# A change to a kernel

A Trainium2 kernel in raw Bass. Each change is traced through the code before it is run; then its result is given, and at the end why.

## The inputs

The reference program's inputs, by name, type and shape:

~~~text
x: float32 [4, 1024, 256]
ctx_1024: float32 [4, 77, 256]
mask_BxSxS2_bk1: bool [4, 1024, 77]
L0_attn_W_kv_down: float32 [256, 128]
L0_attn_W_k_up: float32 [128, 256]
L0_attn_W_v_up: float32 [128, 256]
L0_attn_W_q: float32 [256, 256]
L0_attn_W_q_rope: float32 [256, 32]
L0_attn_W_k_rope: float32 [128, 32]
L0_attn_W_o: float32 [256, 256]
L0_xattn_q_w: float32 [256, 256]
L0_xattn_q_b: float32 [256]
L0_xattn_k_w: float32 [256, 256]
L0_xattn_k_b: float32 [256]
L0_xattn_v_w: float32 [256, 256]
L0_xattn_v_b: float32 [256]
L0_ffn_Wr: float32 [8, 256]
L0_ffn_w1: float32 [8, 256, 512]
L0_ffn_w3: float32 [8, 256, 512]
L0_ffn_w2: float32 [8, 512, 256]
~~~

## The kernel

This version passes the check below. Parts that the changes do not touch are left out, as marked.

~~~python
from contextlib import ExitStack
import numpy as np
import concourse.bass as bass
from concourse import mybir
F32 = mybir.dt.float32
F32R = mybir.dt.float32r
BF16 = mybir.dt.bfloat16
U32 = mybir.dt.uint32
U8 = mybir.dt.uint8
ALU = mybir.AluOpType
ACT = mybir.ActivationFunctionType
AX = mybir.AxisListType
P = 128
B, T, D = 4, 1024, 256
NT = T // P
NH, HD, DR, DC = 16, 16, 32, 128
NS, NSP = 77, 96
E = 8
HG = 4
NG = NH // HG
F = 512
NB = 2 * B * T // P + E
CAP = B * T + P
ROWS = E * CAP + E * P
W_ROW = D + 2
KROWS = 2 * (HD + DR)
ATT_SCALE = 1.0 / float(np.sqrt(HD + DR))
# ... lines 28 to 44 left out
N_PV = len(S2_STEPS)
class Steps:
    def __init__(self, eng, sem, base, per):
        self.eng, self.sem, self.base, self.per, self.n = eng, sem, base, per, 0
# ... lines 49 to 52 left out
def layer(nc, x, ctxT, mask, w_all, kwT, qw, vwT, qb, kb, vb, wrT, w1, w3, w2, ident, causal_q, causal_k, before,
          numbers, filling, rope, out):
    ctx = ExitStack()
    with ctx:
        top = [16512]
        def at(name, shape, dt, offset=None):
            size = int(np.prod(shape[1:])) * mybir.dt.size(dt)
            if offset is None:
                offset = top[0]
                top[0] += (size + 63) // 64 * 64
            return nc.alloc_sbuf_tensor_at(name, shape, dt, offset=offset)
        def region(size):
            top[0] += size
            return top[0] - size
        def sem(name):
            return ctx.enter_context(nc.semaphore(name))
        idf = at("idf", [P, P], F32)
        cst_b = at("cst_b", [P, 3, P], BF16)
        idb, mask_q, mask_k = cst_b[:, 0, :], cst_b[:, 1, :], cst_b[:, 2, :]
        mark = at("mark", [P, 1], F32)
        nhalf = at("nhalf", [P, NT], F32)
# ... lines 74 to 76 left out
        kept = top[0]
# ... lines 78 to 91 left out
        xTh = at("xTh", [P, 2, T], F32R, r2)
        xTl = at("xTl", [P, 2, T], F32R, r2 + 8192)
        oT = at("oT", [P, NG, T], F32, r2)
        r1 = region(32768)
# ... lines 96 to 102 stand in the diff
        kbs = at("kbs", [KROWS, HG, T], F32R, kbs_at)
        rt = at("rt", [DR, 3, HALF], F32, kbs_at)
        att = at("att", [P, NT, D], F32, qs_at)
        x1 = at("x1", [P, NT, D], F32, qs_at + 8192)
        x1T = at("x1T", [P, 2, NT, P], F32, qs_at + 16384)
        xr = at("xr", [P, NT, D], F32, qs_at + 24576)
        x2T = at("x2T", [P, 2, NT, P], F32, qs_at)
        sc = at("sc", [P, NT, NS], F32, kbs_at)
        keep = at("keep", [P, NT, NS], F32, kbs_at + 2496)
# ... lines 112 to 117 stand in the diff
        ids = at("ids", [P, NT], F32)
        picks = at("picks", [P, NT, 2], F32)
        bef = at("bef", [P, P], F32)
# ... lines 121 to 135 left out
        lg = at("lg", [P, 3, NT, E], F32)
# ... lines 137 to 147 left out
        qb_b = at("qb_b", [P, 2, P], F32, qs_at + 11328)
        vb_b = at("vb_b", [P, D], F32, qs_at + 12352)
        ps = ctx.enter_context(nc.psum_tensor("ps", [P, 8, 512], F32))
        scr_q = nc.dram_tensor("scr_q", [B, 2, D, T], F32)
# ... lines 152 to 158 stand in the diff
        s_xm, s_xm_read = sem("xm_ready"), sem("xm_read")
        with nc.Block() as block:
            @block.sync
            def _(sp):
                sp.dma_start(w_in[:, :], w_all).then_inc(s_w, 16)
                sp.dma_start(idf[:, :], ident).then_inc(s_c, 16)
                sp.dma_start(cst_f[:, 0, :], causal_q).then_inc(s_c, 16)
                sp.dma_start(cst_f[:, 1, :], causal_k).then_inc(s_c, 16)
                sp.dma_start(cs[:, :], rope).then_inc(s_c, 16)
                sp.dma_start(bef[:, :], before).then_inc(s_c, 16)
# ... lines 169 to 175 stand in the diff
            def _(act):
                act.dma_start(cxT[:, :, :], ctxT.rearrange("(c p) n -> p c n", p=P)).then_inc(s_cx, 16)
                act.dma_start(kw_s[:, :, :], kwT.rearrange("(c p) n -> p c n", p=P)).then_inc(s_cx, 16)
                act.dma_start(qw_s[:, :, :], qw.rearrange("(c p) n -> p c n", p=P)).then_inc(s_cx, 16)
                act.dma_start(vw_s[:, :, :], vwT.rearrange("(c p) n -> p c n", p=P)).then_inc(s_cx, 16)
                act.dma_start(bias_s[:, 0:2], qb).then_inc(s_cx, 16)
                act.dma_start(bias_s[:, 2:4], kb).then_inc(s_cx, 16)
                act.dma_start(vb_b[:, :], vb.rearrange("(o n) -> o n", o=1).to_broadcast([P, D])).then_inc(s_cx, 16)
                act.wait_ge(s_w, 16)
# ... lines 185 to 190 stand in the diff
                pool.memset(vaug[:, :, :, HD:HD + 1], 1.0).then_inc(s_init, 1)
                pool.memset(px[:, :, :], 0.0).then_inc(s_init, 1)
                pool.memset(one[:, :], 1.0).then_inc(s_init, 1)
                pool.memset(taken[:, :], 0.0).then_inc(s_init, 1)
                pool.memset(nhalf[:, :], -0.5).then_inc(s_init, 1)
                pool.wait_ge(s_init, 8)
                pool.memset(kas[KROWS:KROWS + 1, :, :, :].bitcast(F32), 1.0).then_inc(s_init, 1)
            @block.vector
            def _(dve):
                dve.memset(ps[:, 6:8, :], 0.0).then_inc(s_wl, 1)
                dve.wait_ge(s_c, 144)
                dve.tensor_copy(cst_b[:, 0, :], idf[:, :]).then_inc(s_wl, 1)
                dve.tensor_copy(cst_b[:, 1:3, :], cst_f[:, :, :]).then_inc(s_wl, 1)
                dve.wait_ge(s_cx, 112)
                for c in range(2):
                    dve.tensor_copy(qb_b[:, c, :], bias_s[:, c:c + 1].to_broadcast([P, P])).then_inc(s_qbb, 1)
                dve.wait_ge(s_wh, 1)
                dve.tensor_tensor(wl[:, :], w_in[:, :], wh[:, :].bitcast(F32), ALU.subtract).then_inc(s_wl, 1)
                dve.wait_ge(s_init, 9)
                for c in range(2):
                    dve.wait_ge(s_xk, c + 1)
                    dve.tensor_scalar(kxT[:, c, :], ps[:, c, 0:B * NS], bias_s[:, 2 + c:3 + c], None,
                                      ALU.add).then_inc(s_xk_read, 1)
                for b in range(B):
                    dve.wait_ge(s_xk, 3 + b)
                    dve.tensor_tensor(vall[0:NS, b, :], ps[0:NS, 2 + b, 0:D], vb_b[0:NS, :],
                                      ALU.add).then_inc(s_xm_read, 1)
                for c in range(2):
                    dve.wait_ge(s_xm, c + 1)
                    dve.tensor_copy(m_all[:, c, :, 0:NS],
                                    ps[:, c, 0:B * NS].rearrange("p (b n) -> p b n", b=B)).then_inc(s_xm_read, 1)
                dve.wait_ge(s_xm, 3)
                dve.tensor_copy(brow[:, :, 0:NS],
                                ps[:, 2, 0:B * NS].rearrange("p (b n) -> p b n", b=B)).then_inc(s_xm_read, 1)
            @block.tensor
            def _(pe):
                pe.wait_ge(s_cx, 112)
                for c in range(2):
                    for m in range(2):
                        ins = pe.matmul(ps[:, c, 0:B * NS], kw_s[:, m, c * P:(c + 1) * P], cxT[:, m, :],
                                        start=m == 0, stop=m == 1)
                    ins.then_inc(s_xk, 1)
                for b in range(B):
                    for m in range(2):
                        ins = pe.matmul(ps[0:NS, 2 + b, 0:D], cxT[:, m, b * NS:(b + 1) * NS], vw_s[:, m, :],
                                        start=m == 0, stop=m == 1)
                    ins.then_inc(s_xk, 1)
                pe.wait_ge(s_xk_read, 2)
                for c in range(2):
                    for q in range(2):
                        ins = pe.matmul(ps[:, c, 0:B * NS], qw_s[:, q, c * P:(c + 1) * P], kxT[:, q, :],
                                        start=q == 0, stop=q == 1)
                    ins.then_inc(s_xm, 1)
                pe.wait_ge(s_qbb, 2)
                pe.wait_ge(s_xm_read, 1)
                for q in range(2):
                    ins = pe.matmul(ps[:, 2, 0:B * NS], qb_b[:, q, :], kxT[:, q, :], start=q == 0, stop=q == 1)
                ins.then_inc(s_xm, 1)
        s_x = sem("x_loaded")
# ... lines 250 to 256 left out
        s_s2, s_exp, s_pv = sem("scores_ready"), sem("probs_ready"), sem("probs_used")
# ... lines 258 to 273 left out
        s_left = sem("rows_left")
        s_cr, s_slot = sem("counts_read"), sem("slots_ready")
        s_dve = sem("dve_step")
        DVE_STEPS = 4 * 2 + 1 + NT + 5 + 9 + 4 + 1 + 1 + 4 + 1
        def s1_at(g, n):
# ... lines 279 to 290 stand in the diff
                    pool.dma_start(xa[:, :, :], x[bass.ds((b + 1) % B, 1)].rearrange("o (t p) d -> p (o t) d", p=P)).then_inc(s_x, 16)
                    pool.wait_ge(s_ve2, b + 1)
                    pool.tensor_tensor(rstd[:, 1, :], ve[:, 1, :], nhalf[:, :], ALU.pow).then_inc(s_pow2, 1)
# ... lines 294 to 305 stand in the diff
                    p, cols = g % 2, slice(h * HALF, (h + 1) * HALF)
                    for scr, dst, parts in ((scr_q, qs, (0, 1)), (scr_k, kas, (0, 0))):
                        for r, part in enumerate(parts):
                            src = scr[bass.ds(b, 1), part, g * HG * HD:(g + 1) * HG * HD, cols]
# ... lines 310 to 317 left out
                def place_rope(dst, part, sem_):
# ... lines 319 to 325 left out
                with sp.Fori(0, B) as b:
# ... lines 327 to 334 left out
                    sp.wait_ge(s_left, b + 1)
# ... lines 336 to 347 left out
                    for g in range(NG):
                        sp.wait_ge(s_s1r, b * NG * N_S1 + s1_at(g + 1, 0))
                        sp.dma_start(qs[KROWS:KROWS + 1, g % 2, :, :].bitcast(F32),
                                     nmaxT[:, :].bitcast(F32)).then_inc(s_mx, 16)
                        if g >= 1:
                            for h in range(2):
                                sp.wait_ge(s_s2, (b * NG + g - 1) * N_S2 + (8 * HG if h == 0 else N_S2))
                                load_klow(b, g, h)
                                if g + 1 < NG:
                                    load_heads(b, g + 1, h)
# ... lines 358 to 363 stand in the diff
                    for n, (a, w) in enumerate(terms):
                        ins = pe.matmul(outp, a, w, start=first and n == 0, stop=last and n == len(terms) - 1)
# ... lines 366 to 370 left out
                def s1_unit(b, g, n):
                    slot = (s1_at(g, n) % 2) * 2
                    if s1_at(g, n) >= 2:
                        pe.wait_ge(s_s1r, b * NG * N_S1 + s1_at(g, n) - 1)
# ... lines 375 to 402 left out
                def pv_step(b, g, u):
# ... lines 404 to 408 left out
                    last = S2_STEPS.index((3, 0)) if c == 0 else N_PV - 1
# ... lines 410 to 414 left out
                with pe.Fori(0, B) as b:
                    freed = {"v": (s_vc, 4), "qr": (s_rr, 4), "kr": (s_rr, 4)}
                    pe.wait_ge(s_x, b * 16 + 16)
                    for u, (name, c, h) in enumerate(PROJ):
# ... lines 419 to 428 left out
                        elif name == "ckv":
                            pe.wait_ge(s_pl, b * N_SPLIT + 2 * (h + 1))
                            terms = []
# ... lines 432 to 434 left out
                        elif name == "q":
                            terms = []
# ... lines 437 to 442 left out
                        elif name == "qr":
                            terms = []
# ... lines 445 to 467 left out
                    for g in range(NG):
                        pe.wait_ge(s_mx, (b * NG + g + 1) * 16)
                        klow_here(g, 0)
                        done = 0
# ... lines 472 to 489 left out
                    for t in range(NT + 1):
# ... lines 491 to 496 left out
                        if t >= 1:
# ... lines 498 to 507 left out
                            terms = []
# ... lines 509 to 542 left out
                    for hf in range(2):
                        pe.wait_ge(s_t8r, b * NT + 4 * hf + 4)
# ... lines 545 to 549 left out
                    pe.wait_ge(s_oh, b + 1)
                    picked = oh[:, 2, :, :].rearrange("p t e -> p (t e)")
# ... lines 552 to 557 stand in the diff
                    def high(unit, dst):
                        act.wait_ge(s_pr, b * N_PROJ + unit + 1)
                        act.activation(dst, ring(unit), ACT.Copy).then_inc(s_ph, 1)
                    for u, (name, c, h) in enumerate(PROJ):
# ... lines 562 to 571 left out
                        elif name == "v":
                            act.wait_ge(s_pr, b * N_PROJ + u + 1)
                            act.activation(vaug[:, 2 * h:2 * h + 2, :, 0:HD],
                                           ring(u).rearrange("p (t h d) -> p t h d", t=2, h=NH), ACT.Copy).then_inc(s_vc, 1)
                    for g in range(NG):
                        for u, (j, c) in enumerate(S2_STEPS):
# ... lines 578 to 580 left out
                            for h in range(HG):
                                n = g * N_S2 + u * HG + h
                                act.wait_ge(s_s2, b * NG * N_S2 + n + 1)
                                act.activation(pT[:, u % 3, h, 0:n_q], ps[:, 4 + n % 2, 0:n_q], ACT.Exp,
                                               scale=ATT_SCALE).then_inc(s_exp, 1)
                        act.wait_ge(s_pv, (b * NG + g + 1) * N_PV)
                        act.activation(oT[:, g, :], ps[:, 6:8, :].rearrange("p c n -> p (c n)"), ACT.Copy).then_inc(s_oT, 1)
                    for t in range(NT):
# ... lines 589 to 591 left out
                        act.activation(atth[:, t % 2, :, :], ps[:, 2 + t % 2, 0:D].rearrange("p (c n) -> p c n", c=2),
                                       ACT.Copy).then_inc(s_t2h, 1)
                    def copies(ready, dst, done_sem):
                        for t in range(NT):
                            act.wait_ge(ready, b * NT + t + 1)
                            act.activation(dst[:, :, t, :], ps[:, t % 2, 0:D].rearrange("p (c n) -> p c n", c=2),
                                           ACT.Copy).then_inc(done_sem, 1)
                    copies(s_t4, x1T, s_t4r)
                    act.wait_ge(s_sh, b + 1)
                    act.activation(px[:, :, 0:NS], sc[:, :, :], ACT.Exp, scale=X_SCALE).then_inc(s_xe, 1)
                    for hf in range(2):
                        act.wait_ge(s_t6, b * 2 + hf + 1)
                        act.activation(pxT[:, 4 * hf:4 * hf + 4, :],
                                       ps[0:NSP, 4 + hf, :].rearrange("p (t n) -> p t n", t=4), ACT.Copy).then_inc(s_t6r, 1)
                    copies(s_t8, x2T, s_t8r)
                    act.wait_ge(s_le, b + 1)
# ... lines 608 to 613 stand in the diff
                    step = Steps(dve, s_dve, b, DVE_STEPS)
                    def low(s, unit, dst, high_):
                        dve.wait_ge(s_ph, b * N_SPLIT + s + 1)
                        dve.tensor_tensor(dst, ring(unit), high_.bitcast(F32), ALU.subtract).then_inc(s_pl, 1)
                    for u, (name, c, h) in enumerate(PROJ):
# ... lines 619 to 626 left out
                        elif name in ("qr", "kr"):
                            o, part = ring(u), 0 if name == "qr" else 2
# ... lines 629 to 632 left out
                            dve.wait_ge(s_rr, b * 4 + (part + h + 1))
# ... lines 634 to 709 left out
                    for t in range(NT):
                        dve.wait_ge(s_t7, b * NT + t + 1)
                        dve.scalar_tensor_tensor(x2[:, t, 0:D], ps[:, 6 + t % 2, 0:D], sx[:, 2, t:t + 1], x1[:, t, :],
                                                 ALU.mult, ALU.add).then_inc(s_t7r, 1)
# ... lines 714 to 716 left out
                    for hf in range(2):
                        dve.wait_ge(s_t9, b * 2 + hf + 1)
# ... lines 719 to 723 left out
                    dve.tensor_tensor(lg[:, 0, :, :], lg[:, 0, :, :],
                                      sl[:, 0, :].rearrange("p (t o) -> p t o", o=1).to_broadcast([P, NT, E]),
                                      ALU.subtract).then_inc(s_le, 1)
                    dve.wait_ge(s_lex, b + 1)
# ... lines 728 to 737 stand in the diff
                        return ins
                    def best(t):
                        return dve.max(top8[:, t, :], lg[:, 2, t, :])
# ... lines 741 to 757 left out
                    for k, rows in enumerate((x2, x2b)):
                        dve.tensor_tensor(rows[:, :, D:D + 1], top8[:, :, k:k + 1], g_of, ALU.mult)
                        dve.tensor_scalar(rows[:, :, D + 1], ids[:, :], float(k * B * T), None, ALU.add).then_inc(s_meta, 1)
# ... lines 761 to 776 left out
                    step(dve.tensor_tensor(pos[:, :, :], pos[:, :, :],
                                           exp_at[:, :].rearrange("p (o e) -> p o e", o=1).to_broadcast([P, NT, E]), ALU.add))
                    for k in range(2):
                        step(dve.tensor_tensor(sel[:, k, :, :], pos[:, :, :], oh[:, k, :, :], ALU.mult))
                        step(dve.tensor_reduce(slf[:, k, :], sel[:, k, :, :], AX.X, ALU.add))
# ... lines 782 to 902 stand in the diff
                    ins.then_inc(s_rstep, 1)
                    dve.wait_ge(s_rstep, n_step[0])
                dve.tensor_copy(cnti[:, 2, :], taken[:, :]).then_inc(s_took, 1)
# ... lines 906 to 914 left out
                step(dve.tensor_tensor(own[:, 2, :], num[:, :], own[:, 1, :], ALU.subtract))
                step(dve.tensor_scalar(own[:, 3, :], own[:, 2, :], float(P), None, ALU.mult))
                step(dve.tensor_scalar(own[:, 4, :], own[:, 0, :], float(CAP), None, ALU.mult))
# ... lines 918 to 928 stand in the diff
                    dve.tensor_tensor(xbl[:, p, :, :], ps[:, p, 0:D].rearrange("p (c n) -> p c n", c=2),
                                      xbh[:, p, :, :].bitcast(F32), ALU.subtract).then_inc(s_xl, 1)
                def gate(n, d, uses):
                    p = d % 2
                    dve.wait_ge(s_si, n + 1)
                    dve.wait_ge(s_h3, n + 1)
                    if over(n, 1):
                        dve.wait_ge(s_ht, n - 1)
                    dve.tensor_tensor(hid[:, p, :], ps[:, 4 + p, :], sil[:, p, :], ALU.mult).then_inc(s_hd, 1)
                    if over(n, 3):
                        dve.wait_ge(s_ys[d], uses * 16)
                    dve.tensor_copy(gb[:, d, :], xb[:, d, D:D + 1])
                    dve.tensor_copy(ib[:, d, :], xb[:, d, D + 1:D + 2]).then_inc(s_mt, 1)
                def y_out(n, d):
                    dve.wait_ge(s_y, n + 1)
                    dve.wait_ge(s_mt, n + 1)
                    dve.wait_ge(s_xhf, n + 1)
                    dve.scalar_tensor_tensor(yb[:, d, :], ps[:, 7, 0:D], gb[:, d, :], xhf[:, d % 2, :],
                                             ALU.mult, ALU.add).then_inc(s_yc, 1)
                def block_steps(n, d, uses):
                    if not last(n):
                        low(n + 1, (d + 1) % 2)
                    gate(n, d, uses)
                    if over(n, 0):
                        y_out(n - 1, (d - 1) % DEEP)
# ... lines 954 to 956 left out
                def shift(q):
                    dve.wait_ge(s_zp, q + 1)
                    dve.scalar_tensor_tensor(zbi[:, q, :], zmv[:, q, :, 0], -1.0, zrs[:, q, :],
                                             ALU.mult, ALU.mult).then_inc(s_zb, 1)
                for q in range(NQ):
                    dve.wait_ge(s_z[q], 16)
                    dve.wait_ge(s_z2[q], 16)
                    dve.tensor_tensor(z[:, q, :, :], z[:, q, :, :], z2[:, q, :, :], ALU.add).then_inc(s_za, 1)
                    dve.wait_ge(s_za, q + 1)
                    for t in range(QT):
                        dve.bn_stats(zst[:, q, t, :], z[:, q, t, :]).then_inc(s_zst, 1)
                    for t in range(QT):
                        dve.wait_ge(s_zst, q * QT + t + 1)
                        dve.bn_aggr(zmv[:, q, t, :], zst[:, q, t, :]).then_inc(s_zag, 1)
                    dve.wait_ge(s_zag, (q + 1) * QT)
                    dve.tensor_scalar(zve[:, q, :], zmv[:, q, :, 1], EPS, None, ALU.add).then_inc(s_zv, 1)
# ... lines 973 to 1063 stand in the diff
    c, s = np.cos(ang).astype(np.float32).T, np.sin(ang).astype(np.float32).T
    return np.ascontiguousarray(np.concatenate([c, c, -s, s], 0))
def chunks(w):
    return np.concatenate([w[i:i + P] for i in range(0, w.shape[0], P)], 1)
def kernel(**inputs):
# ... lines 1069 to 1075 left out
    filling = np.zeros((2 * E * P, W_ROW), np.float32)
# ... lines 1077 to 1097 left out
~~~

## The check

Each version is built for the chip and then run in the instruction-level simulator with its race detector on. The run must end, and the outputs must be finite and agree with the reference within bounds. A version can fail by a data race, a semaphore race, a deadlock, NaN or inf, wrong values, a read of memory that it has not written, or a refusal by the build. The simulator fills memory that was never written with NaN and refuses most reads of bytes that still belong to an earlier tile. The race detector takes semaphore waits and drains, with what follows from them, as order. Queue order serves between TensorE's matmuls and transposes, except in the row-tile case below; on another engine it does not order a compute instruction's write after an earlier compute instruction's read, whatever the distance. It also counts as data races, when nothing orders them, two engines on one PSUM bank and 32-partition quadrant, reads included; two matmuls from different row tiles of one tiling mode into one bank and quadrant; and two Pool instructions in which different Q7 cores both read or both write the same 16 partitions, the cores being counted from each operand's start partition. A wait on an engine's compute instruction covers its earlier compute instructions. Most reads of SBUF or PSUM bytes last written under another tensor's name are refused, padding included.

## Change 1, to the kernel above

~~~diff
--- before.py
+++ after.py
@@ -96,7 +96,8 @@
         stg = at("stg", [P, 4, 2, HALF], F32R, r1)
         rs = at("rs", [DR, 4, T], F32R, r1 + 16384)
         pT = at("pT", [P, 3, HG, HALF], F32, r1)
-        kas = at("kas", [KROWS + 1, 2, HG, T], F32R)
+        kas_at = region(32768)
+        kas = at("kas", [KROWS + 1, 2, HG, T], F32R, kas_at)
         qs_at = region(32768)
         qs = at("qs", [KROWS + 1, 2, HG, T], F32R, qs_at)
         kbs_at = region(16384)
@@ -112,6 +113,7 @@
         neg = at("neg", [P, NT, NS], F32, kbs_at + 2 * 2496)
         mk = at("mk", [P, NT, NS], U8, kbs_at + 3 * 2496)
         pxT = at("pxT", [NSP, NT, P], F32, kbs_at + 3 * 2496 + 640)
+        after_kbs = top[0]
         px = at("px", [P, NT, NSP], F32)
         x2 = at("x2", [P, NT, W_ROW], F32)
         x2b = at("x2b", [P, NT, W_ROW], F32, qs_at + 16384)
@@ -152,7 +154,7 @@
         scr_k = nc.dram_tensor("scr_k", [B, 2, D, T], F32)
         sums = nc.dram_tensor("sums", [2 * B * T + 2 * E * P, D], F32)
         xs = nc.dram_tensor("xs", [ROWS, W_ROW], F32)
-        s_spare, s_sc = sem("spare_rows_set"), sem("rows_sorted")
+        s_sc = sem("rows_sorted")
         s_w, s_cx, s_c = sem("w_loaded"), sem("ctx_loaded"), sem("consts_loaded")
         s_wh, s_wl, s_init = sem("w_high_done"), sem("w_low_done"), sem("init_done")
         s_qbb, s_xk, s_xk_read = sem("qb_spread"), sem("xk_ready"), sem("xk_read")
@@ -169,7 +171,6 @@
                 sp.dma_start(num[:, :], numbers[:, 0:NB]).then_inc(s_c, 16)
                 sp.dma_start(exp_at[:, :], numbers[:, NB:NB + E]).then_inc(s_c, 16)
                 sp.dma_start(ids[:, :], numbers[:, NB + E:]).then_inc(s_c, 16)
-                sp.dma_start(xs[E * CAP:ROWS], filling[E * P:]).then_inc(s_spare, 16)
                 sp.wait_ge(s_init, 1)
                 sp.dma_start(wr[:, :, 0:E], wrT.rearrange("(c p) e -> p c e", p=P)).then_inc(s_c, 16)
             @block.scalar
@@ -185,6 +186,7 @@
                 act.activation(wh[:, :], w_in[:, :], ACT.Copy).then_inc(s_wh, 1)
             @block.gpsimd
             def _(pool):
+                pool.dma_start(xs[E * CAP:ROWS], filling[E * P:]).then_inc(s_sc, 16)
                 pool.memset(wr[:, :, :], 0.0).then_inc(s_init, 1)
                 pool.memset(m_all[:, :, :, :], 0.0).then_inc(s_init, 1)
                 pool.memset(vall[:, :, :], 0.0).then_inc(s_init, 1)
@@ -279,12 +281,76 @@
             return g * N_S1 + n
         def ring(i):
             return ps[:, i % RING, :]
+        DEEP = 4
+        assert r1 - kept >= 4 * 2 * E * 2 * F and kas_at == r1 + 32768 and qs_at == r1 + 65536
+        w13h = at("w13h", [P, E, 2, 2, F], F32R, kept)
+        w13l = at("w13l", [P, E, 2, 2, F], F32R, r1)
+        w2s = at("w2s", [P, E, F // P, D], F32, qs_at)
+        top[0] = kbs_at
+        xb = at("xb", [P, DEEP, W_ROW], F32)
+        cmp_ = at("cmp_", [P, 2, NB, E], F32, top[0])
+        own = at("own", [P, 5, NB], F32, top[0] + 2 * NB * E * 4)
+        sil = at("sil", [P, 2, F], F32)
+        hid = at("hid", [P, 2, F], F32)
+        cnt = at("cnt", [P, 3, E], F32)
+        cnti = at("cnti", [P, 3, E], mybir.dt.int32)
+        owner = at("owner", [P, NB], U32)
+        first = at("first", [P, NB], U32)
+        xbh = at("xbh", [P, 2, 2, P], F32R)
+        assert top[0] <= after_kbs
+        top[0] = after_kbs
+        xbl = at("xbl", [P, 2, 2, P], F32R)
+        hidT = at("hidT", [P, 2, F // P, P], F32)
+        yb = at("yb", [P, DEEP, D], F32)
+        xhf = at("xhf", [P, 2, D], F32)
+        gb = at("gb", [P, DEEP, 1], F32)
+        ib = at("ib", [P, DEEP, 1], U32)
+        NQ, QT = 8, B * NT // 8
+        z = at("z", [P, NQ, QT, D], F32, kept)
+        z2 = at("z2", [P, NQ, QT, D], F32, kept + 35840)
+        zbi = at("zbi", [P, NQ, QT], F32, kept + 34816)
+        zst = at("zst", [P, NQ, QT, 6], F32, kept + 32768)
+        zmv = at("zmv", [P, NQ, QT, 2], F32, kept + 33792)
+        zve = at("zve", [P, NQ, QT], F32, kept + 34304)
+        zrs = at("zrs", [P, NQ, QT], F32, kept + 34560)
+        s_rstep = sem("block_list_step")
+        s_took, s_own = sem("counts_whole"), sem("owners_ready")
+        s_pad = sem("fillings_placed")
+        s_wst, s_wsh, s_wsl = [sem(f"w13_loaded{n}") for n in range(2 * E)], sem("w13_high"), sem("w_expert_low")
+        s_w2 = sem("w2_loaded")
+        s_xb = [sem(f"block_rows{d}") for d in range(DEEP)]
+        s_xt, s_xh, s_xl = sem("blockT_ready"), sem("blockT_high"), sem("blockT_low")
+        s_h1, s_h3, s_si, s_hd = sem("h1_ready"), sem("h3_ready"), sem("silu_ready"), sem("hidden_ready")
+        s_ht, s_hc, s_mt = sem("hiddenT_ready"), sem("hiddenT_copied"), sem("block_gates_kept")
+        s_xhf = sem("half_x2_ready")
+        s_y, s_yc = sem("block_y_ready"), sem("block_y_gated")
+        s_ys = [sem(f"block_y_sent{d}") for d in range(DEEP)]
+        s_z = [sem(f"sums_loaded{q}") for q in range(NQ)]
+        s_z2 = [sem(f"second_sums_loaded{q}") for q in range(NQ)]
+        s_za, s_zb = sem("sums_added"), sem("shift3_ready")
+        s_zst, s_zag, s_zv, s_zp, s_zn = sem("stats3"), sem("mean_var3"), sem("var3_ready"), sem("rstd3_ready"), sem("out_normed")
+        s_out = sem("out_saved")
+        def over(n, k):
+            return n > k if isinstance(n, int) else True
+        def last(n):
+            return isinstance(n, int) and n == NB - 1
+        def over_blocks(eng, steps):
+            for n in range(3):
+                steps(n, n, 0)
+            with eng.Fori(0, (NB - DEEP) // DEEP) as m:
+                for k in range(3, 3 + DEEP):
+                    steps(DEEP * m + k, k % DEEP, m + k // DEEP)
+            steps(NB - 1, DEEP - 1, NB // DEEP - 1)
+        def row0(eng, n):
+            return eng.value_load(first[0:1, n:n + 1] if isinstance(n, int) else first[0:1, bass.ds(n, 1)],
+                                  min_val=0, max_val=ROWS - P)
         with nc.Block() as block:
             @block.gpsimd
             def _(pool):
                 pool.dma_start(xa[:, :, :], x[0].rearrange("(t p) d -> p t d", p=P)).then_inc(s_x, 16)
                 with pool.Fori(0, B) as b:
-                    pool.memset(mark[:, :], 0.0).then_inc(s_left, 1)
+                    pool.wait_ge(s_sc, b * 2 * NT * 16 + 16)
+                    pool.tensor_tensor(mark[:, :], nhalf[:, 0:1], nhalf[:, 0:1], ALU.mult).then_inc(s_left, 1)
                     pool.wait_ge(s_ve1, b + 1)
                     pool.tensor_tensor(rstd[:, 0, :], ve[:, 0, :], nhalf[:, :], ALU.pow).then_inc(s_pow1, 1)
                     pool.wait_ge(s_pr, b * N_PROJ + 4)
@@ -294,12 +360,21 @@
                     pool.wait_ge(s_meta, b * 2 + 2)
                     pool.wait_ge(s_x2b, b + 1)
                     pool.wait_ge(s_slot, b * 2 + 2)
+                    pool.wait_ge(s_init, 10)
                     for t in range(NT):
                         for k, rows in enumerate((x2, x2b)):
                             pool.indirect_dma_start(
                                 out=xs[:, :], out_offset=bass.IndirectOffsetOnAxis(slots[:, k, t:t + 1], 0),
                                 in_=rows[:, t, :], in_offset=None).then_inc(s_sc, 16)
-                    pool.wait_ge(s_sc, (b + 1) * 2 * NT * 16)
+                def send(n, d, uses):
+                    pool.wait_ge(s_yc, n + 1)
+                    pool.wait_ge(s_own, 1)
+                    pool.indirect_dma_start(out=sums[:, :], out_offset=bass.IndirectOffsetOnAxis(ib[:, d, :], 0),
+                                            in_=yb[:, d, :], in_offset=None).then_inc(s_ys[d], 16)
+                over_blocks(pool, send)
+                for q in range(NQ):
+                    pool.wait_ge(s_zv, q + 1)
+                    pool.tensor_tensor(zrs[:, q, :], zve[:, q, :], nhalf[:, 0:QT], ALU.pow).then_inc(s_zp, 1)
             @block.sync
             def _(sp):
                 def load_heads(b, g, h):
@@ -358,6 +433,45 @@
                     sp.wait_ge(s_s2, (b + 1) * NG * N_S2)
                     sp.dma_start(xr[:, :, :], x[bass.ds(b, 1)].rearrange("o (t p) d -> p (o t) d", p=P)).then_inc(s_xr, 16)
                     sp.dma_start(mk[:, :, :], mask[bass.ds(b, 1)].rearrange("o (t p) n -> p (o t) n", p=P)).then_inc(s_mk, 16)
+                for e in range(E):
+                    if e == 0:
+                        sp.wait_ge(s_pv, B * NG * N_PV)
+                    for k, w in enumerate((w1, w3)):
+                        sp.dma_start(w13l[:, e, k, :, :].bitcast(F32), w[e].rearrange("(c p) f -> p c f", p=P)
+                                     ).then_inc(s_wst[2 * e + k], 16)
+                sp.wait_ge(s_took, 1)
+                for e in range(E):
+                    n_e = sp.value_load(cnti[0:1, 2, e:e + 1].bitcast(U32), min_val=0, max_val=B * T)
+                    sp.dma_start(xs[bass.ds(n_e + e * CAP, P)], filling[e * P:(e + 1) * P]).then_inc(s_pad, 16)
+                sp.wait_ge(s_own, 1)
+                sp.wait_ge(s_pad, 16 * E)
+                sp.wait_ge(s_sc, B * 2 * NT * 16 + 16)
+                def fetch(n, d):
+                    if over(n, 3):
+                        sp.wait_ge(s_xt, n - 3)
+                        sp.wait_ge(s_mt, n - 3)
+                        sp.wait_ge(s_xhf, n - 3)
+                    sp.wait_ge(s_own, 1)
+                    sp.dma_start(xb[:, d, :], xs[bass.ds(row0(sp, n), P)]).then_inc(s_xb[d], 16)
+                for n in range(DEEP):
+                    fetch(n, n)
+                for e in range(E):
+                    sp.dma_start(w2s[:, e, :, :], w2[e].rearrange("(c p) d -> p c d", p=P)).then_inc(s_w2, 16)
+                with sp.Fori(1, NB // DEEP) as m:
+                    for d in range(DEEP):
+                        fetch(DEEP * m + d, d)
+                for d in range(DEEP):
+                    sp.wait_ge(s_ys[d], NB // DEEP * 16)
+                sp.wait_ge(s_y, NB)
+                for q in range(NQ):
+                    sp.dma_start(z[:, q, :, :], sums[q * QT * P:(q + 1) * QT * P].rearrange("(t p) d -> p t d", p=P)
+                                 ).then_inc(s_z[q], 16)
+                for q in range(NQ):
+                    sp.wait_ge(s_zn, (q + 1) * QT)
+                    t0 = q * QT
+                    sp.dma_start(out[t0 // NT, t0 % NT * P:(t0 % NT + QT) * P].rearrange("(t p) d -> p t d", p=P),
+                                 z[:, q, :, :]).then_inc(s_out, 16)
+                sp.wait_ge(s_out, NQ * 16)
             @block.tensor
             def _(pe):
                 def products(outp, terms, last=True, first=True):
@@ -552,6 +666,50 @@
                     pe.matmul(ps[:, 4, 0:NT * E], bef[:, :], picked, start=True, stop=True)
                     pe.matmul(ps[:, 5, 0:NT * E], one[:, :], picked, start=True, stop=True).then_inc(s_cnt, 1)
                     pe.wait_ge(s_cr, b * 2 + 2)
+                pe.wait_ge(s_own, 1)
+                def turn_rows(n, d, uses):
+                    p = d % 2
+                    pe.wait_ge(s_xb[d], (uses + 1) * 16)
+                    for c in range(2):
+                        ins = pe.transpose(ps[:, p, c * P:(c + 1) * P], xb[:, d, c * P:(c + 1) * P], idf[:, :])
+                    ins.then_inc(s_xt, 1)
+                def expert(n):
+                    return pe.value_load(owner[0:1, n:n + 1] if isinstance(n, int) else owner[0:1, bass.ds(n, 1)],
+                                         min_val=0, max_val=E - 1)
+                def wide(w, e, *at_):
+                    return w[(slice(None), bass.ds(e, 1)) + at_ + (slice(None),)].rearrange("p o f -> p (o f)")
+                def y_block(n, p, e):
+                    pe.wait_ge(s_hc, n + 1)
+                    if over(n, 0):
+                        pe.wait_ge(s_yc, n)
+                    else:
+                        pe.wait_ge(s_w2, E * 16)
+                    for c in range(F // P):
+                        ins = pe.matmul(ps[:, 7, 0:D], hidT[:, p, c, :], wide(w2s, e, c), start=c == 0, stop=c == F // P - 1)
+                    ins.then_inc(s_y, 1)
+                def block_steps(n, d, uses):
+                    p = d % 2
+                    e = expert(n)
+                    if not last(n):
+                        turn_rows(n + 1, (d + 1) % DEEP, uses + (d + 1) // DEEP)
+                    pe.wait_ge(s_wsl, 2 * e + 2)
+                    pe.wait_ge(s_xl, n + 1)
+                    for bank, part, done in ((2, 0, s_h1), (4, 1, s_h3)):
+                        terms = [(a, w, c) for c in range(2) for a, w in ((xbh, w13h), (xbl, w13h), (xbh, w13l))]
+                        for k, (a, w, c) in enumerate(terms):
+                            ins = pe.matmul(ps[:, bank + p, :], a[:, p, c, :], wide(w, e, part, c), start=k == 0, stop=k == len(terms) - 1)
+                        ins.then_inc(done, 1)
+                    if over(n, 0):
+                        y_block(n - 1, 1 - p, expert(n - 1))
+                    pe.wait_ge(s_hd, n + 1)
+                    if over(n, 0):
+                        pe.wait_ge(s_hc, n)
+                    for c in range(F // P):
+                        ins = pe.transpose(ps[:, 6, c * P:(c + 1) * P], hid[:, p, c * P:(c + 1) * P], idf[:, :])
+                    ins.then_inc(s_ht, 1)
+                turn_rows(0, 0, 0)
+                over_blocks(pe, block_steps)
+                y_block(NB - 1, 1, expert(NB - 1))
             @block.scalar
             def _(act):
                 with act.Fori(0, B) as b:
@@ -608,6 +766,44 @@
                     act.activation(lg[:, 1, :, :], lg[:, 0, :, :], ACT.Exp).then_inc(s_lex, 1)
                     act.wait_ge(s_t8, (b + 1) * NT)
                     act.activation(x2b[:, :, 0:D], x2[:, :, 0:D], ACT.Copy).then_inc(s_x2b, 1)
+                act.wait_ge(s_x, (B + 1) * 16)
+                for n in range(2 * E):
+                    act.wait_ge(s_wst[n], 16)
+                    act.activation(w13h[:, n // 2, n % 2, :, :], w13l[:, n // 2, n % 2, :, :].bitcast(F32),
+                                   ACT.Copy).then_inc(s_wsh, 1)
+                def high(n, p):
+                    act.wait_ge(s_xt, n + 1)
+                    if over(n, 1):
+                        act.wait_ge(s_h3, n - 1)
+                    act.activation(xbh[:, p, :, :], ps[:, p, 0:D].rearrange("p (c n) -> p c n", c=2), ACT.Copy).then_inc(s_xh, 1)
+                def block_steps(n, d, uses):
+                    p = d % 2
+                    if not last(n):
+                        high(n + 1, 1 - p)
+                    act.wait_ge(s_h1, n + 1)
+                    if over(n, 1):
+                        act.wait_ge(s_hd, n - 1)
+                    act.activation(sil[:, p, :], ps[:, 2 + p, :], ACT.Silu).then_inc(s_si, 1)
+                    if over(n, 1):
+                        act.wait_ge(s_yc, n - 1)
+                    act.activation(xhf[:, p, :], xb[:, d, 0:D], ACT.Copy, scale=0.5).then_inc(s_xhf, 1)
+                    act.wait_ge(s_ht, n + 1)
+                    if over(n, 1):
+                        act.wait_ge(s_y, n - 1)
+                    act.activation(hidT[:, p, :, :], ps[:, 6, :].rearrange("p (c n) -> p c n", c=F // P), ACT.Copy).then_inc(s_hc, 1)
+                high(0, 0)
+                over_blocks(act, block_steps)
+                for d in range(DEEP):
+                    act.wait_ge(s_ys[d], NB // DEEP * 16)
+                act.wait_ge(s_y, NB)
+                for q in range(NQ):
+                    act.dma_start(z2[:, q, :, :], sums[B * T + q * QT * P:B * T + (q + 1) * QT * P].rearrange(
+                        "(t p) d -> p t d", p=P)).then_inc(s_z2[q], 16)
+                for q in range(NQ):
+                    act.wait_ge(s_zb, q + 1)
+                    for t in range(QT):
+                        act.activation(z[:, q, t, :], z[:, q, t, :], ACT.Identity, bias=zbi[:, q, t:t + 1],
+                                       scale=zrs[:, q, t:t + 1]).then_inc(s_zn, 1)
             @block.vector
             def _(dve):
                 with dve.Fori(0, B) as b:
@@ -728,10 +924,10 @@
                     step(dve.tensor_reduce(sl[:, 1, :], lg[:, 1, :, :], AX.X, ALU.add))
                     step(dve.reciprocal(sl[:, 2, :], sl[:, 1, :]))
                     halves = [slice(0, NT // 2), slice(NT // 2, NT)]
-                    def over(buf, j):
+                    def spread(buf, j):
                         return sl[:, j, :].rearrange("p (t o) -> p t o", o=1)[:, buf, :]
                     def probs(hf):
-                        return dve.tensor_tensor(lg[:, 2, hf, :], lg[:, 1, hf, :], over(hf, 2).to_broadcast([P, NT // 2, E]), ALU.mult)
+                        return dve.tensor_tensor(lg[:, 2, hf, :], lg[:, 1, hf, :], spread(hf, 2).to_broadcast([P, NT // 2, E]), ALU.mult)
                     def find(call, hf):
                         for t in range(hf.start, hf.stop):
                             ins = call(t)
@@ -782,121 +978,6 @@
                         dve.tensor_copy(slots[:, k, :], slf[:, k, :]).then_inc(s_slot, 1)
                     step(dve.tensor_copy(taken[:, :], run_[:, NT - 1, :]))
                     assert step.n == DVE_STEPS, (step.n, DVE_STEPS)
-        top[0] = kept
-        DEEP = 4
-        w1h = at("w1h", [P, E, 2, F], F32R)
-        w1l = at("w1l", [P, E, 2, F], F32R)
-        w3h = at("w3h", [P, E, 2, F], F32R)
-        w3l = at("w3l", [P, E, 2, F], F32R)
-        w2s = at("w2s", [P, E, F // P, D], F32)
-        w_stage = at("w_stage", [P, 4, 2, F], F32)
-        xb = at("xb", [P, DEEP, W_ROW], F32)
-        xbh = at("xbh", [P, 2, 2, P], F32R)
-        xbl = at("xbl", [P, 2, 2, P], F32R)
-        cmp_ = at("cmp_", [P, 2, NB, E], F32, top[0])
-        own = at("own", [P, 5, NB], F32, top[0] + 2 * NB * E * 4)
-        sil = at("sil", [P, 2, F], F32)
-        hid = at("hid", [P, 2, F], F32)
-        hidT = at("hidT", [P, 2, F // P, P], F32)
-        yb = at("yb", [P, DEEP, D], F32)
-        xhf = at("xhf", [P, 2, D], F32)
-        gb = at("gb", [P, DEEP, 1], F32)
-        ib = at("ib", [P, DEEP, 1], U32)
-        cnt = at("cnt", [P, 3, E], F32)
-        cnti = at("cnti", [P, 3, E], mybir.dt.int32)
-        owner = at("owner", [P, NB], U32)
-        first = at("first", [P, NB], U32)
-        NQ, QT = 8, B * NT // 8
-        z = at("z", [P, NQ, QT, D], F32, kept)
-        z2 = at("z2", [P, NQ, QT, D], F32, kept + 35840)
-        zbi = at("zbi", [P, NQ, QT], F32, kept + 34816)
-        zst = at("zst", [P, NQ, QT, 6], F32, kept + 32768)
-        zmv = at("zmv", [P, NQ, QT, 2], F32, kept + 33792)
-        zve = at("zve", [P, NQ, QT], F32, kept + 34304)
-        zrs = at("zrs", [P, NQ, QT], F32, kept + 34560)
-        s_rstep = sem("block_list_step")
-        s_took, s_own = sem("counts_whole"), sem("owners_ready")
-        s_pad = sem("fillings_placed")
-        s_wst, s_wsh, s_wsl = [sem(f"w_stage{i}_loaded") for i in range(4)], sem("w13_high"), sem("w_expert_low")
-        s_w2 = [sem(f"w2_loaded{e}") for e in range(E)]
-        s_xb = [sem(f"block_rows{d}") for d in range(DEEP)]
-        s_xt, s_xh, s_xl = sem("blockT_ready"), sem("blockT_high"), sem("blockT_low")
-        s_h1, s_h3, s_si, s_hd = sem("h1_ready"), sem("h3_ready"), sem("silu_ready"), sem("hidden_ready")
-        s_ht, s_hc, s_mt = sem("hiddenT_ready"), sem("hiddenT_copied"), sem("block_gates_kept")
-        s_xhf = sem("half_x2_ready")
-        s_y, s_yc = sem("block_y_ready"), sem("block_y_gated")
-        s_ys = [sem(f"block_y_sent{d}") for d in range(DEEP)]
-        s_z = [sem(f"sums_loaded{q}") for q in range(NQ)]
-        s_z2 = [sem(f"second_sums_loaded{q}") for q in range(NQ)]
-        s_za, s_zb = sem("sums_added"), sem("shift3_ready")
-        s_zst, s_zag, s_zv, s_zp, s_zn = sem("stats3"), sem("mean_var3"), sem("var3_ready"), sem("rstd3_ready"), sem("out_normed")
-        s_out = sem("out_saved")
-        def over(n, k):
-            return n > k if isinstance(n, int) else True
-        def last(n):
-            return isinstance(n, int) and n == NB - 1
-        def over_blocks(eng, steps):
-            for n in range(3):
-                steps(n, n, 0)
-            with eng.Fori(0, (NB - DEEP) // DEEP) as m:
-                for k in range(3, 3 + DEEP):
-                    steps(DEEP * m + k, k % DEEP, m + k // DEEP)
-            steps(NB - 1, DEEP - 1, NB // DEEP - 1)
-        def row0(eng, n):
-            return eng.value_load(first[0:1, n:n + 1] if isinstance(n, int) else first[0:1, bass.ds(n, 1)],
-                                  min_val=0, max_val=ROWS - P)
-        with nc.Block() as block:
-            @block.sync
-            def _(sp):
-                for n in range(2):
-                    sp.dma_start(w_stage[:, n, :, :], (w1, w3)[n][0].rearrange("(c p) f -> p c f", p=P)).then_inc(s_wst[n], 16)
-                sp.wait_ge(s_took, 1)
-                for e in range(E):
-                    n_e = sp.value_load(cnti[0:1, 2, e:e + 1].bitcast(U32), min_val=0, max_val=B * T)
-                    sp.dma_start(xs[bass.ds(n_e + e * CAP, P)], filling[e * P:(e + 1) * P]).then_inc(s_pad, 16)
-                sp.wait_ge(s_own, 1)
-                sp.wait_ge(s_pad, 16 * E)
-                sp.wait_ge(s_spare, 16)
-                def fetch(n, d):
-                    if over(n, 3):
-                        sp.wait_ge(s_xt, n - 3)
-                        sp.wait_ge(s_mt, n - 3)
-                        sp.wait_ge(s_xhf, n - 3)
-                    sp.dma_start(xb[:, d, :], xs[bass.ds(row0(sp, n), P)]).then_inc(s_xb[d], 16)
-                for n in range(DEEP):
-                    fetch(n, n)
-                for n in range(2, 2 * E):
-                    if n >= 4:
-                        sp.wait_ge(s_wsl, n - 3)
-                    sp.dma_start(w_stage[:, n % 4, :, :], (w1, w3)[n % 2][n // 2].rearrange("(c p) f -> p c f", p=P)
-                                 ).then_inc(s_wst[n % 4], 16)
-                with sp.Fori(1, NB // DEEP) as m:
-                    for d in range(DEEP):
-                        fetch(DEEP * m + d, d)
-                for d in range(DEEP):
-                    sp.wait_ge(s_ys[d], NB // DEEP * 16)
-                sp.wait_ge(s_y, NB)
-                for q in range(NQ):
-                    sp.dma_start(z[:, q, :, :], sums[q * QT * P:(q + 1) * QT * P].rearrange("(t p) d -> p t d", p=P)
-                                 ).then_inc(s_z[q], 16)
-                for q in range(NQ):
-                    sp.wait_ge(s_zn, (q + 1) * QT)
-                    t0 = q * QT
-                    sp.dma_start(out[t0 // NT, t0 % NT * P:(t0 % NT + QT) * P].rearrange("(t p) d -> p t d", p=P),
-                                 z[:, q, :, :]).then_inc(s_out, 16)
-                sp.wait_ge(s_out, NQ * 16)
-            @block.gpsimd
-            def _(pool):
-                def send(n, d, uses):
-                    pool.wait_ge(s_yc, n + 1)
-                    pool.indirect_dma_start(out=sums[:, :], out_offset=bass.IndirectOffsetOnAxis(ib[:, d, :], 0),
-                                            in_=yb[:, d, :], in_offset=None).then_inc(s_ys[d], 16)
-                over_blocks(pool, send)
-                for q in range(NQ):
-                    pool.wait_ge(s_zv, q + 1)
-                    pool.tensor_tensor(zrs[:, q, :], zve[:, q, :], nhalf[:, 0:QT], ALU.pow).then_inc(s_zp, 1)
-            @block.vector
-            def _(dve):
                 n_step = [0]
                 def step(ins):
                     n_step[0] += 1
@@ -918,11 +999,9 @@
                 step(dve.tensor_tensor(first[:, :], own[:, 3, :], own[:, 4, :], ALU.add))
                 dve.tensor_scalar(owner[:, :], own[:, 0, :], float(E - 1), None, ALU.min).then_inc(s_own, 1)
                 for n in range(2 * E):
-                    hi, lo = ((w1h, w1l), (w3h, w3l))[n % 2]
-                    if n % 2:
-                        dve.wait_ge(s_w2[n // 2], 16)
+                    e, k = n // 2, n % 2
                     dve.wait_ge(s_wsh, n + 1)
-                    dve.tensor_tensor(lo[:, n // 2, :, :], w_stage[:, n % 4, :, :], hi[:, n // 2, :, :].bitcast(F32),
+                    dve.tensor_tensor(w13l[:, e, k, :, :], w13l[:, e, k, :, :].bitcast(F32), w13h[:, e, k, :, :].bitcast(F32),
                                       ALU.subtract).then_inc(s_wsl, 1)
                 def low(n, p):
                     dve.wait_ge(s_xh, n + 1)
@@ -973,91 +1052,6 @@
                     if q > 0:
                         shift(q - 1)
                 shift(NQ - 1)
-            @block.scalar
-            def _(act):
-                for e in range(E):
-                    act.dma_start(w2s[:, e, :, :], w2[e].rearrange("(c p) d -> p c d", p=P)).then_inc(s_w2[e], 16)
-                    for n in (2 * e, 2 * e + 1):
-                        hi = (w1h, w3h)[n % 2]
-                        act.wait_ge(s_wst[n % 4], (n // 4 + 1) * 16)
-                        act.activation(hi[:, n // 2, :, :], w_stage[:, n % 4, :, :], ACT.Copy).then_inc(s_wsh, 1)
-                def high(n, p):
-                    act.wait_ge(s_xt, n + 1)
-                    if over(n, 1):
-                        act.wait_ge(s_h3, n - 1)
-                    act.activation(xbh[:, p, :, :], ps[:, p, 0:D].rearrange("p (c n) -> p c n", c=2), ACT.Copy).then_inc(s_xh, 1)
-                def block_steps(n, d, uses):
-                    p = d % 2
-                    if not last(n):
-                        high(n + 1, 1 - p)
-                    act.wait_ge(s_h1, n + 1)
-                    if over(n, 1):
-                        act.wait_ge(s_hd, n - 1)
-                    act.activation(sil[:, p, :], ps[:, 2 + p, :], ACT.Silu).then_inc(s_si, 1)
-                    if over(n, 1):
-                        act.wait_ge(s_yc, n - 1)
-                    act.activation(xhf[:, p, :], xb[:, d, 0:D], ACT.Copy, scale=0.5).then_inc(s_xhf, 1)
-                    act.wait_ge(s_ht, n + 1)
-                    if over(n, 1):
-                        act.wait_ge(s_y, n - 1)
-                    act.activation(hidT[:, p, :, :], ps[:, 6, :].rearrange("p (c n) -> p c n", c=F // P), ACT.Copy).then_inc(s_hc, 1)
-                high(0, 0)
-                over_blocks(act, block_steps)
-                for d in range(DEEP):
-                    act.wait_ge(s_ys[d], NB // DEEP * 16)
-                act.wait_ge(s_y, NB)
-                for q in range(NQ):
-                    act.dma_start(z2[:, q, :, :], sums[B * T + q * QT * P:B * T + (q + 1) * QT * P].rearrange(
-                        "(t p) d -> p t d", p=P)).then_inc(s_z2[q], 16)
-                for q in range(NQ):
-                    act.wait_ge(s_zb, q + 1)
-                    for t in range(QT):
-                        act.activation(z[:, q, t, :], z[:, q, t, :], ACT.Identity, bias=zbi[:, q, t:t + 1],
-                                       scale=zrs[:, q, t:t + 1]).then_inc(s_zn, 1)
-            @block.tensor
-            def _(pe):
-                pe.wait_ge(s_own, 1)
-                def turn_rows(n, d, uses):
-                    p = d % 2
-                    pe.wait_ge(s_xb[d], (uses + 1) * 16)
-                    for c in range(2):
-                        ins = pe.transpose(ps[:, p, c * P:(c + 1) * P], xb[:, d, c * P:(c + 1) * P], idf[:, :])
-                    ins.then_inc(s_xt, 1)
-                def expert(n):
-                    return pe.value_load(owner[0:1, n:n + 1] if isinstance(n, int) else owner[0:1, bass.ds(n, 1)],
-                                         min_val=0, max_val=E - 1)
-                def wide(w, e, c):
-                    return w[:, bass.ds(e, 1), c, :].rearrange("p o f -> p (o f)")
-                def y_block(n, p, e):
-                    pe.wait_ge(s_hc, n + 1)
-                    if over(n, 0):
-                        pe.wait_ge(s_yc, n)
-                    for c in range(F // P):
-                        ins = pe.matmul(ps[:, 7, 0:D], hidT[:, p, c, :], wide(w2s, e, c), start=c == 0, stop=c == F // P - 1)
-                    ins.then_inc(s_y, 1)
-                def block_steps(n, d, uses):
-                    p = d % 2
-                    e = expert(n)
-                    if not last(n):
-                        turn_rows(n + 1, (d + 1) % DEEP, uses + (d + 1) // DEEP)
-                    pe.wait_ge(s_wsl, 2 * e + 2)
-                    pe.wait_ge(s_xl, n + 1)
-                    for bank, wh_, wl_, done in ((2, w1h, w1l, s_h1), (4, w3h, w3l, s_h3)):
-                        terms = [(a, w, c) for c in range(2) for a, w in ((xbh, wh_), (xbl, wh_), (xbh, wl_))]
-                        for k, (a, w, c) in enumerate(terms):
-                            ins = pe.matmul(ps[:, bank + p, :], a[:, p, c, :], wide(w, e, c), start=k == 0, stop=k == len(terms) - 1)
-                        ins.then_inc(done, 1)
-                    if over(n, 0):
-                        y_block(n - 1, 1 - p, expert(n - 1))
-                    pe.wait_ge(s_hd, n + 1)
-                    if over(n, 0):
-                        pe.wait_ge(s_hc, n)
-                    for c in range(F // P):
-                        ins = pe.transpose(ps[:, 6, c * P:(c + 1) * P], hid[:, p, c * P:(c + 1) * P], idf[:, :])
-                    ins.then_inc(s_ht, 1)
-                turn_rows(0, 0, 0)
-                over_blocks(pe, block_steps)
-                y_block(NB - 1, 1, expert(NB - 1))
 def rope_tables():
     inv = (np.float32(1.0) / np.power(np.float32(10000.0), np.arange(0, DR, 2, dtype=np.float32) / np.float32(DR))).astype(np.float32)
     ang = np.outer(np.arange(T, dtype=np.float32), inv).astype(np.float32)
~~~

### Trace

1. The hunks, in order.
 - SBUF map: `kas` gets a named region `kas_at`; `after_kbs = top[0]` is recorded before `px`.
 - Semaphores: `s_spare` is removed; `s_sc` stays.
 - First block: the spare-row DMA into `xs[E * CAP:ROWS]` moves from SP (`s_spare`) to Pool (`s_sc`).
 - Before the second block: the expert-phase buffers are placed over kept, r1, `kas_at`, `qs_at`, `kbs_at` and `after_kbs`; `w13h`/`w13l` replace four weight tensors and `w_stage`; the block loop helpers move up.
 - Pool: the loop gains `wait_ge(s_sc, ...)`, `mark` becomes a `tensor_tensor`, `pool.wait_ge(s_init, 10)` is added, the trailing `s_sc` wait goes, and `send` follows the loop.
 - SP: weight loads, fillings, fetches and output follow its batch loop.
 - PE: the expert phase follows its batch loop; `wide` takes more indices; `y_block` waits `s_w2`.
 - ACT: splits `w13l` into `w13h`, then the expert phase.
 - DVE: `over` renamed `spread`; the second block's end is removed; `w13l` becomes the low part in place.

2. Space. `4*2*E*2*F` is 65536 bytes, so `w13h` needs 65536 below r1; `r1 - kept` depends on left-out lines. `kas_at` follows r1 by 32768 if nothing else takes space: `rs`, `stg`, `pT` have explicit offsets. `qs_at` is then r1 + 65536. `w2s` is 8*4*256*4 = 32768 bytes, exactly the qs region.

3. The kbs region holds 16384 bytes. `xb` 4128 padded to 4160, `sil` 4096, `hid` 4096, `cnt` 128, `cnti` 128, `owner` 320, `first` 320, `xbh` 2048 sum to 15296. `cmp_` and `own` take 4608 + 1440 = 6048, inside `sil` and `hid`. The assert `top[0] <= after_kbs` holds.

4. From `after_kbs`: `xbl` 2048, `hidT` 4096, `yb` 4096, `xhf` 2048, `gb` 64, `ib` 64 total 12416, while `px` 3072 and `x2` 8256 total 11328. The excess of 1088 covers `ids`, `picks`, `bef` and 448 bytes of left-out tensors. Is an old value still needed? `bef` is last read by the PE matmul before `s_cnt`; the first `xhf` write waits `s_h1`, which follows that matmul on PE. `ids` is read by DVE in its batch loop, before `s_own`, and PE waits `s_own`. Both close; the 448 unseen bytes cannot be judged.

5. The combined `s_sc`. The spare DMA adds 16 once; each batch adds 2*8*16 = 256. For b=0 the wait is 16, only the spare DMA can have arrived, so it is met by that DMA. For b=1 it is 272, the whole sum issued so far. For b=3 it is 784, again the whole sum. SP's final wait is 4*256 + 16 = 1040, the full total. Each wait needs every increment issued before it, and none of the next batch is issued until Pool passes it. No ambiguous mix is found.

6. `mark` as `tensor_tensor(mark, nhalf[:, 0:1], nhalf[:, 0:1], ALU.mult)` on Pool reads `nhalf`, set by Pool's eighth memset; `pool.wait_ge(s_init, 8)` in the first block covers that write. Both operands are SBUF on partitions 0 to 127, so each core stays on its own 16 partitions. Legal and ordered.

7. `pool.wait_ge(s_init, 10)`: which instructions bring `s_init` to 10? Pool's first block is printed without a gap between the diff hunk and `@block.vector`. Its increments are `wr` 1, `m_all` 2, `vall` 3, `vaug` 4, `px` 5, `one` 6, `taken` 7, `nhalf` 8, then after `wait_ge(s_init, 8)` the `kas` row 9.

8. Is a tenth supplied by another engine of the first block? SP's DMAs increment `s_w` and `s_c`; ACT's increment `s_cx` and `s_wh`; DVE increments `s_wl`, `s_qbb`, `s_xk_read`, `s_xm_read`; PE increments `s_xk` and `s_xm`. The moved spare DMA increments `s_sc`, not `s_init`. DVE's own `dve.wait_ge(s_init, 9)` agrees with a total of 9.

9. Is a tenth supplied in the second block? Pool's part is fully printed: the old numbering runs from line 283 to 302 without a gap, and the increments are `s_x`, `s_left`, `s_pow1`, `s_pow2`, `s_sc`, then `s_ys` and `s_zp`. None of the added lines on any engine increments `s_init`. Left-out lines in the SP, PE, ACT and DVE loops cannot be read, but every visible initialisation is in the first block, and none of the printed second-block lines touches this semaphore.

10. Trip b=0 on Pool: `s_sc` 16 passes, `mark` raises `s_left` to 1, the two `pow` steps run as DVE feeds them, `s_meta` 2, `s_x2b` 1 and `s_slot` 2 arrive. Then the wait asks for 10 with `s_init` at 9. Pool issues no scatter. SP in trip b=1 asks `s_left` for 2, which only Pool's next trip gives, so SP blocks too. PE, ACT and DVE then stall for data that SP would load. No engine has an instruction left that raises `s_init`.

11. Remaining places, briefly. `w13l` loads wait `s_pv` at B*NG*N_PV = all of the last batch's PV steps before overwriting r1 and `kas`. ACT's `w13h` writes over kept wait `s_x` at (B+1)*16, a value Pool's wrapped prefetch reaches. `w2s` loads over `qs_at` (which holds `x2b`) wait `s_sc` 1040 through the fetches. In-place `w13l` subtraction waits `s_wsh` n+1, after ACT's read. `y_block` for n=0 waits `s_w2` 128 = 8*16. None of these is reached.

12. Weighing: the layout and the merged `s_sc` count hold on the printed lines. The added wait for 10 against nine visible increments stops Pool in the first batch on every schedule, before the expert phase where any lesser hazard could matter. The forecast is a hang, with the left-out lines as the only room for a tenth increment.

Verdict before the run: it deadlocks (chance of passing: 8 in 100).

### Result

The version deadlocked.

~~~text
DeadlockException: Deadlock detected!
simulate(): machine quiescent with 15 timeline(s) still parked — deadlock:
  The program has branches, so an instruction said to be still to come may never run.
  Core 0: PL is stuck at I-302 (RegisterMove, just before kernel.py:366): init_done (Sem106) is 9 and must be >= 10. Everything found on this core that adds to it has run; PL I-161 (Memset, kernel.py:199) is the last in program order.
  Core 0: DVE is stuck at I-6043 (TensorReduce, kernel.py:842): scores_for_max (Sem129) is 132 and must be >= 133. PE I-1214 (Matmult, kernel.py:497) adds 1 on each pass of its loop, and PE is stuck in that loop at I-1213; 131 more instructions would add to it.
  Core 0: SP is stuck at I-492 (DMACopy, kernel.py:385): rows_left (Sem173) is 1 and must be >= 2. PL I-276 (TensorTensor, kern
~~~

## Trying a fix

Steps 7, 8 and 10 found this fault: the message has PL stuck just before line 366 with `init_done` at 9 against 10, and its last adder, the `Memset` at line 199, already run. The repair asks for a count that the printed increments reach.

~~~diff
--- before.py
+++ after.py
@@ -361,5 +361,5 @@
                     pool.wait_ge(s_x2b, b + 1)
                     pool.wait_ge(s_slot, b * 2 + 2)
-                    pool.wait_ge(s_init, 10)
+                    pool.wait_ge(s_init, 9)
                     for t in range(NT):
                         for k, rows in enumerate((x2, x2b)):
~~~

Nine increments are printed and nine have run, so the wait passes in every trip and the scatters raise `s_sc` to 272, 528, 784 and 1040. That frees `s_left` for the next batch. The patch adds no buffer or count. The remaining risk is the expert phase, never reached so far: its buffers lie over regions with left-out users, and the fillings may run beside the last scatters, on disjoint rows of `xs`. The printed waits cover the visible overlaps. Chance of passing: 77 in 100.

The patched version passed the check.

The pass confirms that the wait for nine lets Pool reach its scatters and that the unchanged layout and merged `s_sc` counts satisfy the check; the patched version was not run on a chip. It cures the fault and gives up no part of the change. Whether the loop needs this wait at all was not tested. No other printed line waits for more of `s_init` than nine.

## Why change 1 failed

A wait for at least a count never passes when that count is above the sum of all increments that can come. The rule follows from what `wait_ge` means, and the message shows it at work. Before the change the second block's printed lines held no wait on `s_init`, and the first block's waits ask for at most 9.

A chip would be harmed too (not run): the Trainium skill's page on debugging hangs lists unsatisfiable semaphore waits as a usual cause.

The trace in hindsight. The trace's forecast of a deadlock was right. Steps 7, 8 and 10 decided it and hold. Step 9 needs one correction in its wording: the added wait is itself a printed second-block line that touches `s_init`; none of those lines raises it. Steps 9 and 12 left unread lines in other engines' loops open. The message closes that doubt, since everything found that adds to `init_done` had run. Step 2's size of `r1 - kept` rested on left-out lines, and the build settles its assert. Step 4's 448 unseen bytes drew no objection in the patched version, which also ran the expert phase that step 11 had judged from the printed lines.

To carry over. When a change adds a wait, raises its count or removes an increment, add up the increments on all engines that can run before the wait has passed, each loop's trips included, and compare the total with the number awaited.
